# A change to a kernel

A Trainium2 kernel in raw Bass. Each change is traced through the code before it is run; then its result is given, and at the end why.

## The inputs

From the reference program:

~~~python
kernel_name = 'mk_decoder_preln_d2_seqx_r8_7e9d53'
~~~

The reference program's inputs, by name, type and shape:

~~~text
x: float32 [64, 64, 128]
ctx_1024: float32 [64, 64, 128]
L0_attn_log_Lam_real: float32 [64]
L0_attn_Lam_imag: float32 [64]
L0_attn_B_real: float32 [64, 128]
L0_attn_B_imag: float32 [64, 128]
L0_attn_C_real: float32 [128, 64]
L0_attn_C_imag: float32 [128, 64]
L0_attn_D: float32 [128]
L0_attn_log_dt: float32 [1]
L0_attn_W_out: float32 [128, 128]
L0_attn_b_out: float32 [128]
L0_ffn_centroids: float32 [8, 128]
L0_ffn_routing_bias: float32 [8]
L0_ffn_Wfc_r: float32 [8, 512, 128]
L0_ffn_Wproj_r: float32 [8, 128, 512]
L0_ffn_Wfc_sh: float32 [2, 512, 128]
L0_ffn_Wproj_sh: float32 [2, 128, 512]
L1_attn_Wq: float32 [512, 128]
L1_attn_Wk: float32 [512, 128]
L1_attn_Wv: float32 [1024, 128]
L1_attn_Wg: float32 [1024, 128]
L1_attn_Wo: float32 [128, 1024]
L1_attn_gn_weight: float32 [1024]
L1_attn_gn_bias: float32 [1024]
L1_xattn_wq: float32 [128, 128]
L1_xattn_bq: float32 [128]
L1_xattn_wk: float32 [128, 128]
L1_xattn_bk: float32 [128]
L1_xattn_wv: float32 [128, 128]
L1_xattn_bv: float32 [128]
L1_ffn_Wg: float32 [128, 8]
L1_ffn_bg: float32 [8]
L1_ffn_W1: float32 [8, 128, 512]
L1_ffn_b1: float32 [8, 512]
L1_ffn_W2: float32 [8, 512, 128]
L1_ffn_b2: float32 [8, 128]
~~~

## The kernel

This version passes the check below. Parts that the changes do not touch are left out, as marked.

~~~python
from contextlib import ExitStack
import math
import numpy as np
import concourse.bass as bass
from concourse import mybir
F32 = mybir.dt.float32
F32R = mybir.dt.float32r
I32 = mybir.dt.int32
ACT = mybir.ActivationFunctionType
ALU = mybir.AluOpType
AXIS = mybir.AxisListType
P = 128
D = 128
BATCH, SEQ = 64, 64
TOKENS = BATCH * SEQ
TILES = TOKENS // P
EPS = 1e-5
def need(eng, sem, value):
    if isinstance(value, int) and value <= 0:
        return
    eng.wait_ge(sem, value)
def skewed(eng, items, depth, step, unroll=2, peeled=1, between=None):
# ... lines 23 to 33 left out
class Program:
    def __init__(self, nc, ctx, dram, out):
        self.nc, self.ctx, self.dram, self.out = nc, ctx, dram, out
        self.stored = ctx.enter_context(nc.semaphore("stored"))
        self.phase_ctx, self.phase_sems = None, []
        self.landed = [[ctx.enter_context(nc.semaphore(f"rows_landed{k}")), 0] for k in range(24)]
        self.gathered = [[ctx.enter_context(nc.semaphore(f"rows_gathered{k}")), 0] for k in range(8)]
        self.X = self.sbuf("X", [P, TILES, D])
        self.stats = self.sbuf("stats", [P, TILES, 6])
        self.mean = self.sbuf("mean", [P, TILES])
        self.rstd = self.sbuf("rstd", [P, TILES])
        self.var = self.sbuf("var", [P, TILES])
        self.minus_half = self.sbuf("minus_half", [P, TILES])
        self.ident = self.sbuf("ident", [P, P])
        self.kT = self.sbuf("kT", [D, TOKENS])
        self.v_twice = self.sbuf("v_twice", [P, BATCH, D])
    def sem(self, name):
        handle = self.phase_ctx.enter_context(self.nc.semaphore(name))
        self.phase_sems.append(handle.num)
        return handle
    def transfer_sems(self, held, counts):
        sems, bases = [h[0] for h in held], [h[1] for h in held]
        for k, count in enumerate(counts):
            held[k][1] += 16 * count
        return sems, bases
    def run(self, phase):
# ... lines 60 to 62 left out
        numbers = sorted(self.phase_sems)
        starts = [n for n in numbers if n - 1 not in numbers]
        ends = [n + 1 for n in numbers if n + 1 not in numbers]
        with self.nc.Block() as block:
            @block.sync
            def _(sp):
                for low, high in zip(starts, ends):
                    sp.sem_clear(range(low, high))
    def sbuf(self, name, shape, dt=F32, ctx=None):
        return (ctx or self.ctx).enter_context(self.nc.sbuf_tensor(name, shape, dt))
    def banks(self, name, ctx):
        return [ctx.enter_context(self.nc.psum_tensor(f"{name}_bank{b}", [P, 512], F32)) for b in range(8)]
FIRST = 8
def row_statistics(g, name, sync=None, vector=None, split=False, tensor=None):
    nc = g.nc
    with ExitStack() as ctx:
        diff = g.sbuf(f"{name}_ln_diff", [P, TILES], ctx=ctx)
        var, minus_half, now = g.var, g.minus_half, FIRST if split else TILES
        step = g.sem(f"{name}_ln_stat_step")
        var_ready = g.sem(f"{name}_ln_var_ready")
        filled = g.sem(f"{name}_ln_minus_half_filled")
        rstd_ready = g.sem(f"{name}_ln_rstd_ready")
        st = g.stats
        with nc.Block() as block:
            @block.vector
            def _(dve):
# ... lines 89 to 100 left out
            if sync:
                @block.sync
                def _(sp):
                    sync(sp)
            if tensor:
                @block.tensor
                def _(pe):
                    tensor(pe)
            @block.gpsimd
            def _(pool):
                pool.memset(minus_half[:], -0.5).then_inc(filled, 1)
                pool.wait_ge(filled, 1)
                pool.wait_ge(var_ready, 1)
                pool.tensor_tensor(g.rstd[:, 0:now], var[:, 0:now], minus_half[:, 0:now], ALU.pow)\
                    .then_inc(rstd_ready, 1)
# ... lines 116 to 121 stand in the diff
STATES = 64
TWO_PI_HI = 201.0 / 32.0
# ... lines 124 to 129 left out
def ssm_tables(g, t):
    nc, dram = g.nc, g.dram
    with ExitStack() as ctx:
        def sb(name, shape, dt=F32):
            return g.sbuf(f"ssm_{name}", shape, dt, ctx)
# ... lines 135 to 146 left out
        step = g.sem("ssm_table_step")
# ... lines 148 to 151 left out
        with nc.Block() as block:
            @block.sync
            def _(sp):
# ... lines 155 to 161 left out
            def _(act):
# ... lines 163 to 185 left out
            def _(dve):
                done = [0]
                def seq(ins):
                    done[0] += 1
                    ins.then_inc(step, 1)
                    dve.wait_ge(step, done[0])
# ... lines 192 to 261 left out
        def sb(name, shape):
            return g.sbuf(f"ssm_{name}", shape, ctx=ctx)
        t = {"x_loaded": [g.sem(f"x_loaded{i}") for i in range(4)]}
        for name, shape in (("cos", [P, SEQ]), ("sin", [P, SEQ]), ("decay", [P, GT // SEQ, SEQ]),
                            ("u_cos", [D, P]), ("u_sin", [D, P]), ("w_cos", [P, D]), ("w_sin", [P, D]),
                            ("w_skip", [D, D]), ("b_out", [P, D])):
# ... lines 268 to 281 left out
        S = {k: g.sem(f"ssm_{k}") for k in names}
        batch = lambda ap: ap.rearrange("p (b t) -> p b t", t=SEQ)
        over = lambda ap: ap.unsqueeze(1).to_broadcast([P, GT // SEQ, SEQ])
        N = GROUPS
# ... lines 286 to 354 left out
                def transpose(s):
                    pe.wait_ge(S["xn_ready"], s + 1)
                    need(pe, S["xnT_ready"], s - 1)
                    for j in range(GROUP):
                        last = pe.transpose(bank_t[s % 2][:, j * P:(j + 1) * P], xn[s % 2][:, j, :], g.ident[:])
                    last.then_inc(S["xnT_in_psum"], 1)
# ... lines 361 to 382 left out
HEADS, HEAD = 16, 8
# ... lines 384 to 391 left out
    def __init__(self, g, ctx):
        self.g = g
        self.ctxT = [g.sbuf(f"kv_ctxT{k}", [D, OCT, SEQ], ctx=ctx) for k in range(2)]
        self.wk, self.wv = g.sbuf("kv_wk", [D, D], ctx=ctx), g.sbuf("kv_wv", [D, D], ctx=ctx)
        self.bk = g.sbuf("kv_bk", [D, 1], ctx=ctx)
        self.bank_k = [ctx.enter_context(g.nc.psum_tensor(f"kv_k_psum{k}", [P, 512], F32)) for k in range(2)]
        self.bank_v = [ctx.enter_context(g.nc.psum_tensor(f"kv_v_psum{k}", [P, QUAD, D], F32)) for k in range(2)]
        self.weights = g.sem("kv_weights_loaded")
        self.loaded = [g.sem(f"kv_context_loaded{k}") for k in range(2)]
        self.done, self.copied = g.sem("kv_products_done"), g.sem("kv_copied")
    def sync(self, sp, between):
        dram = self.g.dram
# ... lines 404 to 409 left out
        skewed(sp, OCTS, 0, step, between=between)
# ... lines 411 to 424 left out
        skewed(pe, QUADS, 0, step, 4, peeled=2, between=between)
# ... lines 426 to 436 left out
def attention(g, name, projected):
    nc, dram, kT, v_twice = g.nc, g.dram, g.kT, g.v_twice
    with ExitStack() as ctx:
        def sb(n, shape):
            return g.sbuf(f"{name}_{n}", shape, ctx=ctx)
# ... lines 442 to 458 left out
        bank_s = [ctx.enter_context(nc.psum_tensor(f"{name}_scores{k}", [P, HEADS, SEQ], F32)) for k in range(2)]
# ... lines 460 to 467 left out
        S = {k: g.sem(f"{name}_{k}") for k in names}
# ... lines 469 to 471 left out
        N, UNROLL = TILES, 2 * OTILES
# ... lines 473 to 489 left out
        def warm(pe, count):
            for _ in range(count):
                pe.transpose(bank_x[:, 2 * P:3 * P], g.ident[:], g.ident[:])
        row_statistics(g, name, load_first, clear_first, tensor=lambda pe: warm(pe, 32))
# ... lines 494 to 692 left out
def retention_phase(g):
    nc, dram = g.nc, g.dram
    with ExitStack() as ctx:
        def sb(n, shape):
            return g.sbuf(f"ret_{n}", shape, ctx=ctx)
        def ring(n, shape, size=2):
            return [sb(f"{n}{k}", shape) for k in range(size)]
        H, HP, W = R_HEADS, R_HEADS // 2, R_HEADS * R_VAL
# ... lines 701 to 716 left out
        var, rstd = ring("var", [P, H]), ring("rstd", [P, H])
        minus_half = sb("minus_half", [P, H])
# ... lines 719 to 727 left out
        S = {k: g.sem(f"ret_{k}") for k in names}
        N, UNROLL = TILES, 4
# ... lines 730 to 736 left out
        def load(sp):
            for dst, src in ((wv, "ret_wv"), (wqk, "ret_wqk"), (cos, "ret_cos"), (sin, "ret_sin"),
                             (decay, "ret_decay"), (wg, "ret_wg"), (wo, "ret_wo"), (gn_w, "ret_gn_w"),
                             (gn_b, "ret_gn_b")):
                sp.dma_start(dst[:], dram[src]).then_inc(S["loaded"], 16)
# ... lines 742 to 755 left out
                        pool.tensor_tensor(rstd[b][:], var[b][:], minus_half[:], ALU.pow).then_inc(S["rstd_ready"], 1)
# ... lines 757 to 1029 left out
EXPERTS, FFN = 8, 512
FT = FFN // P
BIG = 1.0e38
TOP_K = 2
GTILES = GROUP
# ... lines 1035 to 1042 stand in the diff
        size = min(sizes[min(len(lots), len(sizes) - 1)], count - first)
        lots.append((first, size))
        first += size
    return lots
class SharedExperts:
    def __init__(self, g, name, ctx, spec, f, bank_h, bank_y):
        self.g, self.spec, self.f, self.bank_h, self.bank_y = g, spec, f, bank_h, bank_y
        self.hidden = [g.sbuf(f"{name}_hidden{k}", [P, FT, GT], ctx=ctx) for k in range(2)]
        self.up_done, self.hidden_ready = g.sem(f"{name}_up_done"), g.sem(f"{name}_hidden_ready")
        self.down_done, self.y_added = g.sem(f"{name}_down_done"), g.sem(f"{name}_y_added")
    def tensor(self, pe, first, last, between=None):
        f = self.f
        for u in range(first, last + 1):
            if u < last:
                group, e = u // 2, u % 2
                for j in range(FT):
                    need(pe, self.hidden_ready, FT * (u - 1) + j + 1)
# ... lines 1060 to 1065 stand in the diff
                pe.wait_ge(self.hidden_ready, FT * (m + 1))
                if e == 0:
                    need(pe, self.y_added, n - 1)
                for t in range(GTILES):
                    for j in range(FT):
                        done = pe.matmul(self.bank_y[n % 2][:, t * D:(t + 1) * D],
                                         self.hidden[e][:, j, t * P:(t + 1) * P], f["w_down"][:, e, j, :],
                                         start=(e == 0 and t == 0 and j == 0),
# ... lines 1074 to 1080 stand in the diff
                act.wait_ge(self.up_done, FT * u + j + 1)
                need(act, self.down_done, u - 1)
                self.g.nc.scalar.activation(self.hidden[u % 2][:, j, :], self.bank_h[j][:], self.spec["gelu"])\
                    .then_inc(self.hidden_ready, 1)
            if between:
                between(u)
    def vector(self, dve, n):
        dve.wait_ge(self.down_done, 2 * (n + 1))
        x = self.g.X[:, GTILES * n:GTILES * (n + 1), :]
        dve.tensor_tensor(x, self.bank_y[n % 2][:].rearrange("p (t d) -> p t d", d=D), x, ALU.add)\
            .then_inc(self.y_added, 1)
class Turn:
    def __init__(self, g, name, ctx):
        self.cell = g.sbuf(f"{name}_turn_cell", [P, 1], ctx=ctx)
        self.done = g.sem(f"{name}_turn_done")
        self.source, self.taken = g.ident, 0
    def __call__(self, pool, *waits):
        need(pool, self.done, self.taken)
        for sem, value in waits:
            need(pool, sem, value)
        pool.tensor_tensor(self.cell[:], self.source[:, 0:1], self.source[:, 0:1], ALU.add).then_inc(self.done, 1)
# ... lines 1102 to 1116 stand in the diff
        pair, slots = sb("weights", [P, TOP_K, TILES]), sb("slots", [P, TOP_K, TILES], I32)
        w_up, w_down = sb("w_up", [D, E, FFN]), sb("w_down", [P, E, FT, D])
        owner, source = sb("owner", [1, M], I32), sb("source", [P, M], I32)
        xn, xnT = sb("xn", [P, TILES, D]), sb("xnT", [D, TOKENS])
        x_in = xn
        weight = [pair[:, n, :] for n in range(TOP_K)]
        if biased:
# ... lines 1124 to 1135 stand in the diff
        top, rec = sb("top", [P, TILES]), sb("rec", [P, TILES])
# ... lines 1137 to 1147 stand in the diff
        y_out = [sb(f"y_out{k}", [P, STORED, D]) for k in range(Y_RING)]
        rows = [h[:].rearrange("p n t d -> p t n d") for h in hot_row]
        bank = g.banks(name, ctx)
        bank_l = bank[4][:, 0:TILES * EXPERTS].rearrange("p (t e) -> p t e", e=EXPERTS)
        bank_p, bank_c = (bank[5][:, 256 * k:256 * k + 256].rearrange("p (t e) -> p t e", e=EXPERTS) for k in range(2))
        bank_s = bank[4] if E0 else bank[6]
        bank_x, bank_h, bank_y = bank[2:4], bank[0:2], bank[4:6]
# ... lines 1155 to 1161 stand in the diff
        stored = [g.sem(f"{name}_y_stored{k}") for k in range(Y_RING)]
        added = [g.sem(f"{name}_added{n}") for n in range(TOP_K)]
# ... lines 1164 to 1175 stand in the diff
        if biased:
            weight_loads += [(b_up[:], dram[spec["b_up"]]), (b_down[:], dram[spec["b_down"]].partition_broadcast(P))]
        def load(sp):
            for dst, src in loads:
                sp.dma_start(dst, src).then_inc(S["loaded"], 16)
            for dst, src in weight_loads:
                sp.dma_start(dst, src).then_inc(S["weights_loaded"], 16)
        def owner_of(kind, tile):
            _, (value,) = nc.values_load_multi_w_load_instructions(
# ... lines 1185 to 1204 stand in the diff
                if spec["last"]:
                    for m in range(GROUPS):
                        sp.wait_ge(added[1], GTILES * (m + 1))
                        sp.dma_start(g.out.rearrange("(i p) d -> p i d", p=P)[:, GTILES * m:GTILES * (m + 1), :],
                                     g.X[:, GTILES * m:GTILES * (m + 1), :]).then_inc(g.stored, 16)
                    sp.wait_ge(g.stored, 16 * GROUPS)
# ... lines 1211 to 1220 stand in the diff
                        x = g.X[:, GTILES * q:GTILES * (q + 1), :]
# ... lines 1222 to 1228 stand in the diff
                            waits += [(S["xn_added"], GROUPS)]
                    turn(pool, *waits)
                    for s in range(begin, begin + size):
                        pool.indirect_dma_start(
# ... lines 1233 to 1241 stand in the diff
                            tile = GTILES * m + t
                            pool.indirect_dma_start(
                                out=rows[m % 2][:, t, n, :], out_offset=None, in_=slots_y[part][:, :],
                                in_offset=bass.IndirectOffsetOnAxis(ap=slots[:, n, tile:tile + 1], axis=0))\
                                .then_inc(gathered[m], 16)
            @block.vector
            def _(dve):
                done = [0]
                def seq(ins):
# ... lines 1251 to 1259 stand in the diff
                dve.wait_ge(S["logits_in_psum"], TILES)
                seq(dve.tensor_tensor(logit[:], bank_l, per_token(gate_b), ALU.add))
# ... lines 1262 to 1271 left out
                dve.tensor_tensor(both[:], first[:], second[:], ALU.add).then_inc(S["both_ready"], 1)
# ... lines 1273 to 1275 left out
                if spec["kind"] == "sigmoid":
                    dve.wait_ge(S["exp_out"], 1)
# ... lines 1278 to 1282 left out
                    dve.tensor_tensor(pair[:], pair[:], top[:].unsqueeze(1).to_broadcast([P, TOP_K, TILES]),
                                      ALU.subtract).then_inc(S["exp_in"], 1)
                else:
# ... lines 1286 to 1303 stand in the diff
                    before_it = part * EXPERTS
                    seq(dve.tensor_scalar(tile_end[:, experts_of(part)], tile_end[:, experts_of(part)],
                                          tile_end[:, before_it - 1:before_it], None, ALU.subtract))
                seq(dve.tensor_tensor(offset[:], tile_end[:], tiles[:], ALU.subtract))
                seq(dve.scalar_tensor_tensor(out=offset[:], in0=offset[:], scalar=float(P), in1=earlier[:],
                                             op0=ALU.mult, op1=ALU.subtract))
                seq(dve.tensor_tensor(running[:], running[:], per_tile[:], ALU.subtract))
# ... lines 1311 to 1319 stand in the diff
                seq(dve.tensor_scalar(row_int[:], slots[:], P - 1, None, ALU.bitwise_and))
                seq(dve.tensor_scalar(tile_int[:], slots[:], 7, None, ALU.logical_shift_right))
                seq(dve.tensor_copy(row_of[:], row_int[:]))
                seq(dve.tensor_copy(tile_of[:], tile_int[:]))
# ... lines 1324 to 1355 stand in the diff
                    dve.wait_ge(S["exp_out"], 2)
                else:
# ... lines 1358 to 1371 left out
                dve.wait_ge(S["owner_ready"], parts)
                held = {}
                for s in range(M + 2):
                    if biased and s < M:
# ... lines 1376 to 1387 stand in the diff
                                          b_up[:, bass.ds(held[m], 1), :].unsqueeze(3).to_broadcast(shape), ALU.add)\
                            .then_inc(S["biased"], 1)
                    m = s - 2
# ... lines 1391 to 1397 stand in the diff
                        if biased:
                            ins = dve.tensor_tensor(out, y, b_down[:, bass.ds(held.pop(m), 1), :], ALU.add)
                        else:
# ... lines 1401 to 1424 stand in the diff
                            dve.bn_stats(g.stats[:, GTILES * m + t, :], g.X[:, GTILES * m + t, :])
            @block.scalar
            def _(act):
# ... lines 1428 to 1431 left out
                if spec["kind"] == "sigmoid":
                    act.wait_ge(S["step"], 1)
# ... lines 1434 to 1451 left out
                for s in range(M + 1):
# ... lines 1453 to 1455 left out
                    if m >= 0:
                        act.wait_ge(S["biased"] if biased else S["up_done"], m + 1)
                        need(act, S["y_in_psum"], m - 1)
                        nc.scalar.activation(hidden[m % 2][:].rearrange("p j t -> p (j t)"),
                                             before_gelu[m % 2][:].rearrange("p j t -> p (j t)") if biased
                                             else bank_h[m % 2][:], spec["gelu"]).then_inc(S["hidden_ready"], 1)
                if shared:
# ... lines 1463 to 1468 stand in the diff
                        pe.wait_ge(S["xn_ready"], s + 1)
                        need(pe, S["xnT_ready"], s - 3)
                        pe.transpose(bank[s % 4][:, 0:P], xn[:, s, :], g.ident[:]).then_inc(S["xnT_in_psum"], 1)
                    m = s - 2
                    if m >= 0:
                        pe.wait_ge(S["xnT_ready"], m + 1)
                        pe.matmul(bank_l[:, m, :], xnT[:, m * P:(m + 1) * P], gate_w[:], start=True, stop=True)\
# ... lines 1476 to 1533 stand in the diff
                                             w_down[:, bass.ds(expert + E0, 1), j, :],
# ... lines 1535 to 1550 stand in the diff
    attention(g, "a0", False)
def xattn1(g):
    attention(g, "a1", True)
PHASES = (ssm_phase, xattn0, ffn0, retention_phase, xattn1, ffn1)
def launch_inputs(inputs):
    a = {k: np.ascontiguousarray(v) for k, v in inputs.items()}
    flip = lambda m: np.ascontiguousarray(m.T)
    out = {
        "x": a["x"].reshape(TOKENS, D),
        "ident": np.eye(P, dtype=np.float32),
        "time_row": np.tile(np.arange(SEQ, dtype=np.float32), (P, 1)),
# ... lines 1562 to 1577 left out
        "rank": np.tile(np.arange(EXPERTS, 0, -1, dtype=np.float32), (P, 1)),
# ... lines 1579 to 1585 left out
        "f1_down": a["L1_ffn_W2"].reshape(EXPERTS, FT, P, D).transpose(2, 0, 1, 3),
# ... lines 1587 to 1593 stand in the diff
        "ret_wv": flip(a["L1_attn_Wv"]).reshape(D, R_HEADS, R_VAL),
# ... lines 1595 to 1606 left out
def kernel(**inputs):
# ... lines 1608 to 1611 left out
    dram = {k: nc.dram_tensor(f"in_{k}", a.shape, mybir.dt.from_np(a.dtype), kind="ExternalInput").ap()
# ... lines 1613 to 1617 left out
~~~

## The check

Each version is built for the chip and then run in the instruction-level simulator with its race detector on. The run must end, and the outputs must be finite and agree with the reference within bounds. A version can fail by a data race, a semaphore race, a deadlock, NaN or inf, wrong values, a read of memory that it has not written, or a refusal by the build. The simulator fills memory that was never written with NaN and refuses most reads of bytes that still belong to an earlier tile. The race detector takes semaphore waits and drains, with what follows from them, as order. Queue order serves between TensorE's matmuls and transposes, except in the row-tile case below; on another engine it does not order a compute instruction's write after an earlier compute instruction's read, whatever the distance. It also counts as data races, when nothing orders them, two engines on one PSUM bank and 32-partition quadrant, reads included; two matmuls from different row tiles of one tiling mode into one bank and quadrant; and two Pool instructions in which different Q7 cores both read or both write the same 16 partitions, the cores being counted from each operand's start partition. A wait on an engine's compute instruction covers its earlier compute instructions. Most reads of SBUF or PSUM bytes last written under another tensor's name are refused, padding included.

## Change 1, to the kernel above

~~~diff
--- before.py
+++ after.py
@@ -116,6 +116,34 @@
 def rest_of_rstd(g, pool, ready):
     pool.tensor_tensor(g.rstd[:, FIRST:TILES], g.var[:, FIRST:TILES], g.minus_half[:, FIRST:TILES], ALU.pow)\
         .then_inc(ready, 1)
+class RowStatistics:
+    def __init__(self, g, name, ctx):
+        self.g, self.diff = g, g.sbuf(f"{name}_ln_diff", [P, TILES], ctx=ctx)
+        self.step, self.var_ready = g.sem(f"{name}_ln_stat_step"), g.sem(f"{name}_ln_var_ready")
+        self.filled, self.rstd_ready = g.sem(f"{name}_ln_minus_half_filled"), g.sem(f"{name}_ln_rstd_ready")
+    def vector(self, dve):
+        g, st, var, diff = self.g, self.g.stats, self.g.var, self.diff
+        dve.tensor_tensor(g.mean[:], st[:, :, 1], st[:, :, 4], ALU.add)
+        dve.tensor_tensor(diff[:], st[:, :, 1], st[:, :, 4], ALU.subtract)
+        dve.tensor_tensor(var[:], st[:, :, 2], st[:, :, 5], ALU.add).then_inc(self.step, 1)
+        dve.wait_ge(self.step, 1)
+        dve.tensor_scalar(g.mean[:], g.mean[:], 0.5, None, ALU.mult)
+        dve.tensor_tensor(diff[:], diff[:], diff[:], ALU.mult)
+        dve.tensor_scalar(var[:], var[:], 1.0 / D, EPS, ALU.mult, ALU.add).then_inc(self.step, 1)
+        dve.wait_ge(self.step, 2)
+        dve.scalar_tensor_tensor(out=var[:], in0=diff[:], scalar=0.25, in1=var[:],
+                                 op0=ALU.mult, op1=ALU.add).then_inc(self.var_ready, 1)
+    def gpsimd(self, pool):
+        g = self.g
+        pool.memset(g.minus_half[:], -0.5).then_inc(self.filled, 1)
+        pool.wait_ge(self.filled, 1)
+        pool.wait_ge(self.var_ready, 1)
+        for tiles in (slice(0, FIRST), slice(FIRST, TILES)):
+            pool.tensor_tensor(g.rstd[:, tiles], g.var[:, tiles], g.minus_half[:, tiles], ALU.pow)\
+                .then_inc(self.rstd_ready, 1)
+    def wait(self, eng, tile):
+        if tile in (0, FIRST):
+            eng.wait_ge(self.rstd_ready, 1 if tile < FIRST else 2)
 GROUP = 4
 GROUPS = TILES // GROUP
 GT = GROUP * P
@@ -1035,8 +1063,8 @@
 STORED, Y_RING = 2, 4
 W_RING = 3
 FIRST_UNITS = 6
-def slot_tiles(parts):
-    return (TOP_K * TOKENS // parts + EXPERTS * (P - 1)) // P
+def slot_tiles(token_tiles):
+    return (TOP_K * token_tiles * P + EXPERTS * (P - 1)) // P
 def in_lots(count, sizes):
     lots, first = [], 0
     while first < count:
@@ -1060,6 +1088,8 @@
                     pe.matmul(self.bank_h[j][:], f["w_up"][:, e, j * P:(j + 1) * P],
                               f["xnT"][:, group * GT:(group + 1) * GT], start=True, stop=True)\
                         .then_inc(self.up_done, 1)
+            if between:
+                between(u, "up")
             m = u - 1
             if m >= first:
                 n, e = m // 2, m % 2
@@ -1074,7 +1104,7 @@
                                          stop=(e == 1 and t == GTILES - 1 and j == FT - 1))
                 done.then_inc(self.down_done, 1)
             if between:
-                between(u)
+                between(u, "down")
     def scalar(self, act, first, last, between=None):
         for u in range(first, last):
             for j in range(FT):
@@ -1102,15 +1132,22 @@
         self.taken += 1
 def ffn_phase(g, name, spec):
     nc, dram = g.nc, g.dram
-    biased, E0, parts = spec["b_up"] is not None, spec["shared"], spec["parts"]
-    E, N, PTILES, V = E0 + EXPERTS, slot_tiles(spec["parts"]), TILES // spec["parts"], spec["parts"] * EXPERTS
-    M, PGROUPS = parts * N, GROUPS // parts
+    biased, E0, part_tiles = spec["b_up"] is not None, spec["shared"], spec["part_tiles"]
+    parts, E, PM = len(part_tiles), E0 + EXPERTS, max(part_tiles)
+    V = parts * EXPERTS
+    counts = [slot_tiles(t) for t in part_tiles]
+    M, NM = sum(counts), max(counts)
+    start = [sum(counts[:part]) for part in range(parts + 1)]
+    first_tile = [sum(part_tiles[:part]) for part in range(parts + 1)]
+    first_group = [t // GTILES for t in first_tile]
+    part_of = [part for part in range(parts) for _ in range(counts[part])]
     RING = TILES
-    lots = [(part * N + first, size) for part in range(parts)
-            for first, size in in_lots(N, (1, 1, 2, 4) if part == 0 else (4,))]
-    lot_of = {first + t: n for n, (first, size) in enumerate(lots) for t in range(size)}
-    stores = [(part, first, size) for part in range(parts) for first, size in in_lots(N, (STORED,))]
-    store_of = {part * N + first + t: n for n, (part, first, size) in enumerate(stores) for t in range(size)}
+    lots = [(start[part] + begin, size) for part in range(parts)
+            for begin, size in in_lots(counts[part], (1, 1, 2, 4) if part == 0 else (4,))]
+    lot_of = {begin: n for n, (begin, _) in enumerate(lots)}
+    stores = [(part, begin, size) for part in range(parts) for begin, size in in_lots(counts[part], (STORED,))]
+    store_of = {start[part] + begin + t: n for n, (part, begin, size) in enumerate(stores) for t in range(size)}
+    stores_of = [sum(1 for part, _, _ in stores if part < upto) for upto in range(parts + 1)]
     with ExitStack() as ctx:
         def sb(n, shape, dt=F32):
             return g.sbuf(f"{name}_{n}", shape, dt, ctx=ctx)
@@ -1124,12 +1161,12 @@
             b_up, b_down = sb("b_up", [P, EXPERTS, FT]), sb("b_down", [P, EXPERTS, D])
             before_gelu = [sb(f"before_gelu{k}", [P, FT, P]) for k in range(2)]
         xn_rows = nc.dram_tensor(f"{name}_xn_rows", (TOKENS, D), F32, kind="Internal").ap()
-        slots_y = [nc.dram_tensor(f"{name}_slots_y{part}", (N * P, D), F32, kind="Internal").ap()
-                   for part in range(parts)]
-        by_token, by_expert = [P, TILES, EXPERTS], [P, V, PTILES]
+        slots_y = [nc.dram_tensor(f"{name}_slots_y{part}", (counts[part] * P, D), F32,
+                                  kind="Internal").ap() for part in range(parts)]
+        by_token, by_expert = [P, TILES, EXPERTS], [P, V, PM]
         gate_w, gate_b = sb("gate_w", [D, EXPERTS]), sb("gate_b", [P, EXPERTS])
         rank, before, all_ones = sb("rank", [P, EXPERTS]), sb("before", [P, P]), sb("all_ones", [P, P])
-        tile_starts, tile_numbers = sb("tile_starts", [P, TILES]), sb("tile_numbers", [P, N])
+        tile_starts, tile_numbers = sb("tile_starts", [P, TILES]), sb("tile_numbers", [P, NM])
         row_numbers, token_rows = sb("row_numbers", [P, P]), sb("token_rows", [P, TILES])
         logit, key, score, both = sb("logit", by_token), sb("key", by_token), sb("score", by_token), sb("both", by_token)
         first, second, place = sb("first", by_token), sb("second", by_token), sb("place", by_token)
@@ -1137,11 +1174,11 @@
         ones_row, per_tile, running, over = (sb(k, by_expert) for k in ("ones_row", "per_tile", "running", "over"))
         earlier, count, tiles = sb("earlier", [P, V]), sb("count", [P, V]), sb("tiles", [P, V])
         tile_end, offset = sb("tile_end", [P, V]), sb("offset", [P, V])
-        ended, tile_owner = sb("ended", [1, N, EXPERTS]), sb("tile_owner", [1, N])
+        ended, tile_owner = sb("ended", [1, NM, EXPERTS]), sb("tile_owner", [1, NM])
         row_of, tile_of = (sb(k, [P, TOP_K, TILES]) for k in ("row_of", "tile_of"))
         row_int, tile_int = (sb(k, [P, TOP_K, TILES], I32) for k in ("row_int", "tile_int"))
         hot_row = [sb(f"hot_row{k}", [P, TOP_K, GTILES, P]) for k in range(2)]
-        hot_tile = [sb(f"hot_tile{k}", [P, TOP_K, GTILES, N]) for k in range(2)]
+        hot_tile = [sb(f"hot_tile{k}", [P, TOP_K, GTILES, NM]) for k in range(2)]
         xT = [sb(f"xT{k}", [D, P]) for k in range(2)]
         w_tile = [sb(f"w_tile{k}", [D, FFN]) for k in range(W_RING)]
         hidden = [sb(f"hidden{k}", [P, FT, P]) for k in range(2)]
@@ -1155,7 +1192,7 @@
         shared = SharedExperts(g, f"{name}_s", ctx, spec, {"w_up": w_up, "w_down": w_down, "xnT": xnT},
                                bank[0:4], bank[6:8]) if E0 else None
         names = ("loaded", "weights_loaded", "xn_ready", "xnT_in_psum", "xnT_ready", "logits_in_psum", "step", "exp_in",
-                 "exp_out", "both_ready", "counts_in_psum", "constants_set", "rstd_ready", "rows_stored", "xn_added",
+                 "exp_out", "both_ready", "counts_in_psum", "constants_set", "rows_stored", "xn_added",
                  "owner_ready", "hot_ready", "hot_used", "source_ready", "xT_in_psum", "xT_ready",
                  "w_ready", "up_done", "biased", "hidden_ready", "y_in_psum", "y_ready")
         S = {k: g.sem(f"{name}_{k}") for k in names}
@@ -1164,12 +1201,11 @@
         landed, landed_base = g.transfer_sems(g.landed, [size for _, size in lots])
         gathered, gathered_base = g.transfer_sems(g.gathered, [TOP_K * GTILES] * GROUPS)
         turn = Turn(g, name, ctx)
-        h_read = S["biased"] if biased else S["hidden_ready"]
         bc = lambda ap: ap[:].unsqueeze(2).to_broadcast(by_token)
         per_token = lambda ap: ap[:].unsqueeze(1).to_broadcast(by_token)
         loads = [(gate_w[:], dram[spec["gate_w"]]), (gate_b[:], dram[spec["gate_b"]].to_broadcast([P, EXPERTS])),
                  (rank[:], dram["rank"]), (before[:], dram["before"]), (tile_starts[:], dram["tile_starts"]),
-                 (tile_numbers[:], dram["tile_numbers"][:, 0:N]), (row_numbers[:], dram["row_numbers"]),
+                 (tile_numbers[:], dram["tile_numbers"][:, 0:NM]), (row_numbers[:], dram["row_numbers"]),
                  (token_rows[:], dram["token_rows"])]
         n_loads = len(loads)
         weight_loads = [(w_up[:], dram[spec["w_up"]]), (w_down[:], dram[spec["w_down"]])]
@@ -1185,20 +1221,34 @@
                 owner[0:1, tile:tile + 1], engines=(kind,), min_val=0, max_val=EXPERTS - 1,
                 skip_runtime_bounds_check_because="a minimum with EXPERTS - 1 bounds them")
             return value
+        def add_rows(dve, m, quarter):
+            n, half = quarter // 2, quarter % 2
+            if quarter == 0:
+                dve.wait_ge(gathered[m], gathered_base[m] + 16 * TOP_K * GTILES)
+                if shared:
+                    dve.wait_ge(shared.y_added, m + 1)
+            elif quarter == 2:
+                dve.wait_ge(added[0], GTILES * (m + 1))
+            for t in (2 * half, 2 * half + 1):
+                tile = GTILES * m + t
+                x = g.X[:, tile, :]
+                dve.scalar_tensor_tensor(out=x, in0=rows[m % 2][:, t, n, :], scalar=pair[:, n, tile:tile + 1], in1=x,
+                                         op0=ALU.mult, op1=ALU.add).then_inc(added[n], 1)
         def stores_done(eng, upto):
             for k in range(Y_RING):
                 need(eng, stored[k], 16 * len(range(k, upto, Y_RING)))
-        row_statistics(g, name, load, split=True)
+        statistics = RowStatistics(g, name, ctx)
         with nc.Block() as block:
             @block.sync
             def _(sp):
+                load(sp)
                 by_partition = xn_rows.rearrange("(p t) d -> p t d", t=TILES)
                 for q in range(GROUPS):
                     sp.wait_ge(S["xn_ready"], GTILES * (q + 1))
                     sp.dma_start(by_partition[:, GTILES * q:GTILES * (q + 1), :], xn[:, GTILES * q:GTILES * (q + 1), :])\
                         .then_inc(S["rows_stored"], 16)
                 for n, (part, begin, size) in enumerate(stores):
-                    sp.wait_ge(S["y_ready"], part * N + begin + size)
+                    sp.wait_ge(S["y_ready"], start[part] + begin + size)
                     sp.dma_start(slots_y[part].rearrange("(j p) d -> p j d", p=P)[:, begin:begin + size, :],
                                  y_out[n % Y_RING][:, 0:size, :]).then_inc(stored[n % Y_RING], 16)
                 sp.wait_ge(S["rows_stored"], 16 * GROUPS)
@@ -1211,10 +1261,11 @@
                 stores_done(sp, len(stores))
             @block.gpsimd
             def _(pool):
-                rest_of_rstd(g, pool, S["rstd_ready"])
+                statistics.gpsimd(pool)
                 pool.memset(all_ones[:], 1.0).then_inc(S["constants_set"], 1)
                 pool.memset(ones_row[:], 1.0).then_inc(S["constants_set"], 1)
                 pool.memset(earlier[:], 0.0).then_inc(S["constants_set"], 1)
+                pool.memset(per_tile[:], 0.0).then_inc(S["constants_set"], 1)
                 if spec["plus_xn"]:
                     for q in range(GROUPS):
                         pool.wait_ge(S["xn_ready"], GTILES * (q + 1))
@@ -1222,7 +1273,7 @@
                         pool.tensor_tensor(x, x, xn[:, GTILES * q:GTILES * (q + 1), :], ALU.add)\
                             .then_inc(S["xn_added"], 1)
                 for n, (begin, size) in enumerate(lots):
-                    waits = [(S["source_ready"], begin // N + 1), (S["xT_in_psum"], begin + size - RING)]
+                    waits = [(S["source_ready"], part_of[begin] + 1), (S["xT_in_psum"], begin + size - RING)]
                     if n == 0:
                         waits += [(S["rows_stored"], 16 * GROUPS)]
                         if spec["plus_xn"]:
@@ -1233,9 +1284,9 @@
                             out=x_in[:, s % RING, :], out_offset=None, in_=xn_rows[:, :],
                             in_offset=bass.IndirectOffsetOnAxis(ap=source[:, s:s + 1], axis=0)).then_inc(landed[n], 16)
                 for m in range(GROUPS):
-                    part = m // PGROUPS
-                    if m % PGROUPS == 0:
-                        stores_done(pool, len(stores) * (part + 1) // parts)
+                    part = max(p for p in range(parts) if first_group[p] <= m)
+                    if m in first_group:
+                        stores_done(pool, stores_of[part + 1])
                     turn(pool, (added[1], GTILES * (m - 1)), (S["hot_used"], GROUPS))
                     for t in range(GTILES):
                         for n in range(TOP_K):
@@ -1251,9 +1302,9 @@
                     done[0] += 1
                     ins.then_inc(S["step"], 1)
                     dve.wait_ge(S["step"], done[0])
+                statistics.vector(dve)
                 for s in range(TILES):
-                    if s == FIRST:
-                        dve.wait_ge(S["rstd_ready"], 1)
+                    statistics.wait(dve, s)
                     dve.tensor_scalar(xn[:, s, :], g.X[:, s, :], g.mean[:, s:s + 1], g.rstd[:, s:s + 1],
                                       ALU.subtract, ALU.mult).then_inc(S["xn_ready"], 1)
                 dve.wait_ge(S["loaded"], 16 * n_loads)
@@ -1286,18 +1337,18 @@
                     dve.tensor_tensor(place[:], logit[:], bc(top), ALU.subtract).then_inc(S["exp_in"], 1)
                     dve.wait_ge(S["exp_out"], 1)
                 dve.wait_ge(S["counts_in_psum"], 1)
-                dve.wait_ge(S["constants_set"], 3)
+                dve.wait_ge(S["constants_set"], 4)
                 experts_of = lambda part: slice(part * EXPERTS, (part + 1) * EXPERTS)
-                tiles_of = lambda part: slice(part * PTILES, (part + 1) * PTILES)
+                tiles_of = lambda part: slice(first_tile[part], first_tile[part + 1])
                 for part in range(parts):
-                    seq(dve.tensor_copy(per_tile[:, experts_of(part), :],
+                    seq(dve.tensor_copy(per_tile[:, experts_of(part), 0:part_tiles[part]],
                                         bank_c[:, tiles_of(part), :].rearrange("p t e -> p e t")))
                 flat = lambda ap: ap[:].rearrange("p e t -> p (e t)")
                 seq(dve.tensor_tensor_scan(flat(running), flat(ones_row), flat(per_tile), 0.0, ALU.mult, ALU.add))
-                seq(dve.tensor_copy(earlier[:, 1:V], running[:, 0:V - 1, PTILES - 1]))
-                seq(dve.tensor_tensor(count[:], running[:, :, PTILES - 1], earlier[:], ALU.subtract))
+                seq(dve.tensor_copy(earlier[:, 1:V], running[:, 0:V - 1, PM - 1]))
+                seq(dve.tensor_tensor(count[:], running[:, :, PM - 1], earlier[:], ALU.subtract))
                 seq(dve.tensor_tensor(over[:], count[:].unsqueeze(2).to_broadcast(by_expert),
-                                      tile_starts[:, 0:PTILES].unsqueeze(1).to_broadcast(by_expert), ALU.is_gt))
+                                      tile_starts[:, 0:PM].unsqueeze(1).to_broadcast(by_expert), ALU.is_gt))
                 seq(dve.tensor_reduce(tiles[:], over[:], AXIS.X, ALU.add))
                 seq(dve.tensor_tensor_scan(tile_end[:], flat(ones_row)[:, 0:V], tiles[:], 0.0, ALU.mult, ALU.add))
                 for part in range(parts - 1, 0, -1):
@@ -1311,9 +1362,10 @@
                 for part in range(parts):
                     at = logit[:, tiles_of(part), :]
                     seq(dve.tensor_tensor(at, bank_p[:, tiles_of(part), :],
-                                          running[:, experts_of(part), :].rearrange("p e t -> p t e"), ALU.add))
+                                          running[:, experts_of(part), 0:part_tiles[part]].rearrange("p e t -> p t e"),
+                                          ALU.add))
                     seq(dve.tensor_tensor(at, at, offset[:, experts_of(part)].unsqueeze(1)
-                                          .to_broadcast([P, PTILES, EXPERTS]), ALU.add))
+                                          .to_broadcast([P, part_tiles[part], EXPERTS]), ALU.add))
                 for n, one_hot in enumerate((first, second)):
                     total(rec[:], logit, one_hot)
                     seq(dve.tensor_copy(slots[:, n, :], rec[:]))
@@ -1324,32 +1376,36 @@
                 def hot(q):
                     b, at = q % 2, slice(GTILES * q, GTILES * (q + 1))
                     need(dve, S["hot_used"], q - 1)
-                    shape = [P, TOP_K, GTILES, N]
-                    seq(dve.tensor_tensor(hot_tile[b][:], tile_numbers[:].unsqueeze(1).unsqueeze(1).to_broadcast(shape),
+                    N = counts[max(p for p in range(parts) if first_group[p] <= q)]
+                    shape, out = [P, TOP_K, GTILES, N], hot_tile[b][:, :, :, 0:N]
+                    seq(dve.tensor_tensor(out, tile_numbers[:, 0:N].unsqueeze(1).unsqueeze(1).to_broadcast(shape),
                                           tile_of[:, :, at].unsqueeze(3).to_broadcast(shape), ALU.is_equal))
-                    dve.tensor_tensor(hot_tile[b][:], hot_tile[b][:],
-                                      token_rows[:, at].unsqueeze(1).unsqueeze(3).to_broadcast(shape), ALU.mult)
+                    dve.tensor_tensor(out, out, token_rows[:, at].unsqueeze(1).unsqueeze(3).to_broadcast(shape),
+                                      ALU.mult)
                     shape = [P, TOP_K, GTILES, P]
                     dve.tensor_tensor(hot_row[b][:], row_numbers[:].unsqueeze(1).unsqueeze(1).to_broadcast(shape),
                                       row_of[:, :, at].unsqueeze(3).to_broadcast(shape), ALU.is_equal)\
                         .then_inc(S["hot_ready"], 1)
                 def sources(part):
-                    dve.wait_ge(S["hot_used"], PGROUPS * (part + 1))
-                    dve.tensor_copy(source[:, part * N:(part + 1) * N], bank_s[:, 0:N]).then_inc(S["source_ready"], 1)
+                    dve.wait_ge(S["hot_used"], first_group[part + 1])
+                    dve.tensor_copy(source[:, start[part]:start[part + 1]], bank_s[:, 0:counts[part]])\
+                        .then_inc(S["source_ready"], 1)
                 def add_shared(m):
                     dve.wait_ge(S["xn_added"], m + 1)
                     shared.vector(dve, m)
                 if shared:
                     add_shared(0)
-                for q in range(PGROUPS):
+                for q in range(first_group[1]):
                     hot(q)
-                shape = [1, N, EXPERTS]
                 for part in range(parts):
-                    seq(dve.tensor_tensor(ended[:], tile_end[0:1, experts_of(part)].unsqueeze(1).to_broadcast(shape),
-                                          tile_numbers[0:1, :].unsqueeze(2).to_broadcast(shape), ALU.is_le))
-                    seq(dve.tensor_reduce(tile_owner[:], ended[:], AXIS.X, ALU.add))
-                    seq(dve.tensor_scalar(tile_owner[:], tile_owner[:], float(EXPERTS - 1), None, ALU.min))
-                    dve.tensor_copy(owner[:, part * N:(part + 1) * N], tile_owner[:]).then_inc(S["owner_ready"], 1)
+                    N = counts[part]
+                    shape, numbers = [1, N, EXPERTS], tile_numbers[0:1, 0:N].unsqueeze(2)
+                    seq(dve.tensor_tensor(ended[:, 0:N, :], tile_end[0:1, experts_of(part)].unsqueeze(1).to_broadcast(shape),
+                                          numbers.to_broadcast(shape), ALU.is_le))
+                    seq(dve.tensor_reduce(tile_owner[:, 0:N], ended[:, 0:N, :], AXIS.X, ALU.add))
+                    seq(dve.tensor_scalar(tile_owner[:, 0:N], tile_owner[:, 0:N], float(EXPERTS - 1), None, ALU.min))
+                    dve.tensor_copy(owner[:, start[part]:start[part + 1]], tile_owner[:, 0:N])\
+                        .then_inc(S["owner_ready"], 1)
                     dve.wait_ge(S["owner_ready"], part + 1)
                 sources(0)
                 if spec["kind"] == "sigmoid":
@@ -1376,12 +1432,10 @@
                         held[s] = owner_of(mybir.EngineType.DVE, s)
                     if s < M:
                         dve.wait_ge(S["xT_in_psum"], s + 1)
-                        need(dve, S["up_done"], s - 1)
                         dve.tensor_copy(xT[s % 2][:], bank_x[s % 2][:, 0:P]).then_inc(S["xT_ready"], 1)
                     m = s - 1
                     if biased and 0 <= m < M:
                         dve.wait_ge(S["up_done"], m + 1)
-                        need(dve, S["hidden_ready"], m - 1)
                         shape = [P, 1, FT, P]
                         dve.tensor_tensor(before_gelu[m % 2][:].unsqueeze(1),
                                           bank_h[m % 2][:].rearrange("p (o j t) -> p o j t", o=1, t=P),
@@ -1391,7 +1445,7 @@
                     if 0 <= m < M:
                         dve.wait_ge(S["y_in_psum"], m + 1)
                         n = store_of[m]
-                        at = (m % N) - stores[n][1]
+                        at = m - start[stores[n][0]] - stores[n][1]
                         if at == 0:
                             need(dve, stored[n % Y_RING], 16 * (n // Y_RING))
                         y, out = bank_y[m % 2][:, 0:D].unsqueeze(1), y_out[n % Y_RING][:, at:at + 1, :]
@@ -1401,24 +1455,18 @@
                             ins = dve.tensor_copy(out, y)
                         ins.then_inc(S["y_ready"], 1)
                     if parts > 1 and s in HOT_LATER:
-                        hot(PGROUPS + HOT_LATER.index(s))
+                        hot(first_group[1] + HOT_LATER.index(s))
                         if s == HOT_LATER[-1]:
                             sources(1)
-                for m in range(GROUPS):
+                    if parts > 1:
+                        for m, begin in enumerate(ADDED_AT):
+                            if s in range(begin, begin + 4):
+                                add_rows(dve, m, s - begin)
+                for m in range(len(ADDED_AT) if parts > 1 else 0, GROUPS):
                     if shared and m >= FIRST_UNITS // 2:
                         add_shared(m)
-                    dve.wait_ge(gathered[m], gathered_base[m] + 16 * TOP_K * GTILES)
-                    for n in range(TOP_K):
-                        if n:
-                            dve.wait_ge(added[0], GTILES * (m + 1))
-                        elif shared:
-                            dve.wait_ge(shared.y_added, m + 1)
-                        for t in range(GTILES):
-                            tile = GTILES * m + t
-                            x = g.X[:, tile, :]
-                            dve.scalar_tensor_tensor(out=x, in0=rows[m % 2][:, t, n, :],
-                                                     scalar=pair[:, n, tile:tile + 1], in1=x,
-                                                     op0=ALU.mult, op1=ALU.add).then_inc(added[n], 1)
+                    for quarter in range(4):
+                        add_rows(dve, m, quarter)
                     if not spec["last"]:
                         dve.wait_ge(added[1], GTILES * (m + 1))
                         for t in range(GTILES):
@@ -1463,6 +1511,10 @@
                     shared.scalar(act, FIRST_UNITS, 2 * GROUPS)
             @block.tensor
             def _(pe):
+                def warm(count):
+                    for _ in range(count):
+                        pe.transpose(bank[7][:, 0:P], g.ident[:], g.ident[:])
+                warm(WARM_START)
                 pe.wait_ge(S["loaded"], 16 * n_loads)
                 for s in range(TILES + 2):
                     if s < TILES:
@@ -1476,58 +1528,59 @@
                             .then_inc(S["logits_in_psum"], 1)
                 def prefix():
                     pe.wait_ge(S["both_ready"], 1)
-                    pe.wait_ge(S["constants_set"], 3)
+                    pe.wait_ge(S["constants_set"], 4)
                     pe.matmul(bank_p, before[:], both[:], start=True, stop=True)
                     pe.matmul(bank_c, all_ones[:], both[:], start=True, stop=True).then_inc(S["counts_in_psum"], 1)
                 def collect(q):
                     pe.wait_ge(S["hot_ready"], q + 1)
-                    if q % PGROUPS == 0:
-                        need(pe, S["source_ready"], q // PGROUPS)
+                    part = max(p for p in range(parts) if first_group[p] <= q)
+                    if q == first_group[part]:
+                        need(pe, S["source_ready"], part)
                     for n in range(TOP_K):
                         for t in range(GTILES):
-                            opens = q % PGROUPS == 0 and n == 0 and t == 0
-                            closes = q % PGROUPS == PGROUPS - 1 and n == TOP_K - 1 and t == GTILES - 1
-                            last = pe.matmul(bank_s[:, 0:N], hot_row[q % 2][:, n, t, :], hot_tile[q % 2][:, n, t, :],
-                                             start=opens, stop=closes)
+                            opens = q == first_group[part] and n == 0 and t == 0
+                            closes = q == first_group[part + 1] - 1 and n == TOP_K - 1 and t == GTILES - 1
+                            last = pe.matmul(bank_s[:, 0:counts[part]], hot_row[q % 2][:, n, t, :],
+                                             hot_tile[q % 2][:, n, t, 0:counts[part]], start=opens, stop=closes)
                     last.then_inc(S["hot_used"], 1)
                 pe.wait_ge(S["weights_loaded"], 16 * len(weight_loads))
                 if shared:
-                    COLLECT = {3: (0, 1), 4: (2, 3, 4), 5: (5, 6, 7)}
-                    def between(unit):
-                        if unit == 1:
+                    COLLECT = {(3, "up"): (0,), (3, "down"): (1,), (4, "up"): (2, 3), (4, "down"): (4, 5),
+                               (5, "up"): (6,), (5, "down"): (7,)}
+                    def between(*place):
+                        if place == (1, "up"):
                             prefix()
-                        for q in COLLECT.get(unit, ()):
+                        for q in COLLECT.get(place, ()):
                             collect(q)
                     shared.tensor(pe, 0, FIRST_UNITS, between)
                 else:
                     prefix()
-                    for q in range(PGROUPS):
+                    warm(WARM_COUNT)
+                    for q in range(first_group[1]):
                         collect(q)
-                    for _ in range(WARM_UP):
-                        pe.transpose(bank[7][:, 0:P], g.ident[:], g.ident[:])
+                    warm(WARM_UP)
                 pe.wait_ge(S["owner_ready"], parts)
                 held = {}
                 for s in range(M + 2):
                     if s < M:
-                        held[s] = owner_of(mybir.EngineType.PE, s)
-                        n = lot_of[s]
-                        pe.wait_ge(landed[n], landed_base[n] + 16 * lots[n][1])
-                        need(pe, S["xT_ready"], s - 1)
+                        if s in lot_of:
+                            n = lot_of[s]
+                            pe.wait_ge(landed[n], landed_base[n] + 16 * lots[n][1])
                         pe.transpose(bank_x[s % 2][:, 0:P], x_in[:, s % RING, :], g.ident[:])\
                             .then_inc(S["xT_in_psum"], 1)
                     m = s - 1
                     if 0 <= m < M:
                         pe.wait_ge(S["xT_ready"], m + 1)
                         pe.wait_ge(S["w_ready"], m + 1)
-                        need(pe, h_read, m - 1)
                         for j in range(FT):
                             last = pe.matmul(bank_h[m % 2][:, j * P:(j + 1) * P],
                                              w_tile[m % W_RING][:, j * P:(j + 1) * P], xT[m % 2][:], start=True, stop=True)
+                            if j == 1:
+                                held[m] = owner_of(mybir.EngineType.PE, m)
                         last.then_inc(S["up_done"], 1)
                     m = s - 2
                     if 0 <= m < M:
                         pe.wait_ge(S["hidden_ready"], m + 1)
-                        need(pe, S["y_ready"], m - 1)
                         expert = held.pop(m)
                         for j in range(FT):
                             last = pe.matmul(bank_y[m % 2][:, 0:D].unsqueeze(1), hidden[m % 2][:, j, :],
@@ -1535,16 +1588,17 @@
                                              start=(j == 0), stop=(j == FT - 1))
                         last.then_inc(S["y_in_psum"], 1)
                     if parts > 1 and s - 1 in HOT_LATER:
-                        collect(PGROUPS + HOT_LATER.index(s - 1))
+                        collect(first_group[1] + HOT_LATER.index(s - 1))
                 if shared:
                     shared.tensor(pe, FIRST_UNITS, 2 * GROUPS)
-HOT_LATER = (4, 9, 14, 19)
-WARM_UP = 24
+HOT_LATER = (4, 10, 16)
+ADDED_AT = (63, 69, 75)
+WARM_START, WARM_COUNT, WARM_UP = 28, 60, 40
 def ffn0(g):
-    ffn_phase(g, "f0", dict(kind="sigmoid", plus_xn=True, parts=1, last=False, shared=2, gelu=ACT.Gelu, gate_w="f0_gate_w",
+    ffn_phase(g, "f0", dict(kind="sigmoid", plus_xn=True, part_tiles=(32,), last=False, shared=2, gelu=ACT.Gelu, gate_w="f0_gate_w",
                             gate_b="L0_ffn_routing_bias", w_up="f0_up", w_down="f0_down", b_up=None))
 def ffn1(g):
-    ffn_phase(g, "f1", dict(kind="softmax", plus_xn=False, parts=2, last=True, shared=0, gelu=ACT.Gelu_apprx_tanh,
+    ffn_phase(g, "f1", dict(kind="softmax", plus_xn=False, part_tiles=(20, 12), last=True, shared=0, gelu=ACT.Gelu_apprx_tanh,
                             gate_w="L1_ffn_Wg", gate_b="L1_ffn_bg", w_up="f1_up", w_down="f1_down",
                             b_up="L1_ffn_b1", b_down="L1_ffn_b2"))
 def xattn0(g):
@@ -1587,7 +1641,7 @@
         "L1_ffn_b1": a["L1_ffn_b1"].reshape(EXPERTS, FT, P).transpose(2, 0, 1), "L1_ffn_b2": a["L1_ffn_b2"],
         "before": np.triu(np.ones((P, P), np.float32), 1),
         "tile_starts": np.tile(P * np.arange(TILES, dtype=np.float32), (P, 1)),
-        "tile_numbers": np.tile(np.arange(slot_tiles(1), dtype=np.float32), (P, 1)),
+        "tile_numbers": np.tile(np.arange(slot_tiles(TILES), dtype=np.float32), (P, 1)),
         "row_numbers": np.tile(np.arange(P, dtype=np.float32), (P, 1)),
         "token_rows": np.arange(TOKENS, dtype=np.float32).reshape(P, TILES),
         "ret_wqk": flip(np.concatenate([a["L1_attn_Wq"], a["L1_attn_Wk"]])),
~~~

### Trace

1. The diff, hunk by hunk.
 - `RowStatistics` moves the statistics into the main block: `g.stats`, `g.mean`, `g.var`, `g.rstd`, `diff`, four semaphores.
 - `slot_tiles` takes token tiles.
 - `SharedExperts.tensor` calls `between` twice per unit.
 - `ffn_phase` gets uneven `part_tiles`, `counts`, `start`, `first_group`, `part_of`, `stores_of`; `lot_of` holds lot starts only.
 - `per_tile`, `hot_tile`, `ended`, `tile_owner`, `tile_numbers` use PM or NM; `per_tile` gets a memset; `constants_set` goes to 4.
 - `add_rows` is partly placed inside the f1 tile loop at `ADDED_AT`.
 - Warm transposes go to `bank[7]`.
 - In the tile loop, waits on `up_done` and `hidden_ready` (DVE) and on `xT_ready`, `h_read`, `y_ready` (PE) are removed; `owner_of` for PE moves between matmuls.
 - `HOT_LATER` gets three entries.

2. Statistics. The DVE waits `step` 1 before it rereads mean, diff and var, and `step` 2 before the last var. Pool waits `filled` and `var_ready`, then increments `rstd_ready` twice in order. The DVE waits 1 at tile 0 and 2 at tile 8. The mean halving precedes the instruction that gives `step` 2, so it is covered. Each `rstd` slice has its wait.

3. Counts. f0: (8192 + 1016) // 128 = 71. f1: (5120 + 1016) // 128 = 47 and (3072 + 1016) // 128 = 31, so M = 78, NM = 47, `start` = [0, 47, 78], `first_group` = [0, 5, 8]. f1 lots: part 0 gives 3 + 11 = 14, part 1 gives 8, 22 in all against 24 `landed` semaphores; f0 has 20. Stores are 24 + 16, `stores_of` = [0, 24, 40]. Pool waits for 24 at m = 0 and 40 at m = 5. These fit.

4. Is padding in `per_tile` defined? For part 1, columns 12 to 19 are not copied, but `pool.memset(per_tile[:], 0.0)` and `wait_ge(S["constants_set"], 4)` precede the scan. `running[:, :, PM - 1]` then carries the total through zeros, and `tile_starts[:, 0:PM]` counts up to 20 tiles. `hot` writes columns 0:N and `collect` reads 0:counts[part] with the same part. Values and coverage agree.

5. Can the later groups lock? DVE at s = 4 issues `hot(5)`, PE collects 5 at its s = 5 after `source_ready` 1. At s = 16 the DVE waits `hot_used` 8; PE at s = 17 needs `xT_ready` 17 and `hidden_ready` 16, both fed by DVE work earlier in its s = 16. No cycle.

6. `add_rows` in f1: m = 0 at s = 63..66 waits `gathered[0]`, which needs 24 stores (y tiles to 46, DVE s = 48) and the last lot's `xT_in_psum` 46. Pool's m = 2 waits `added[1]` 4, reached at s = 66; DVE asks for it at s = 75. m = 3 needs 8, reached at s = 72. The tail takes m = 3..7. Quarter 2 waits `added[0]` before rewriting X. This closes.

7. Warm transposes read `g.ident`, kept from the start, and write `bank[7]`. In f0 that bank is later `shared.bank_y[1]`, written by the same TensorE queue. Nothing reads the warm output. The extra SBUF is about 2 KiB.

8. Shared order in f0. The prefix moves to (1, "up") and uses bank 5; shared units use banks 0-3 and 6-7. `add_shared(0)` needs `down_done` 2, given at u = 2, and `collect(0)` follows at (3, "up"). No block.

9. Removed wait before `xT[s % 2]` is rewritten. Its last reader is the up matmul s-2, in PE iteration s-1. The DVE waits `xT_in_psum` s+1, whose transpose is issued after that matmul; a wait covers earlier instructions. Closed for all s < M.

10. Removed PE wait before the transpose into `bank_x[s % 2]`. The reader is DVE copy s-2. PE iteration s-1 waited `xT_ready` at m + 1 = s-1. Closed.

11. Removed `h_read` and the DVE's `hidden_ready`. `bank_h[m % 2]` and `before_gelu[m % 2]` were last read for tile m-2. PE iteration m runs the down step of m-2 after `hidden_ready` m-1, then iteration m+1 writes the bank. In f1 the activation waited `biased` m-1, and the DVE's own `up_done` m+1 wait carries the same order to `before_gelu`. Closed.

12. Removed `need(pe, S["y_ready"], m - 1)`. Down step m writes `bank_y[m % 2]` in PE iteration m+2; the DVE reads y of m-2 in its iteration m. What else orders them? In a middle trip, m = 30: PE iteration 32 first does the up step for 31 with `xT_ready` 32. That copy is in DVE iteration 31, after y 28 in iteration 30. So the read is covered.

13. Last trip in f0, M = 71, m = 70, PE iteration s = 72. Its up step would be m = 71, and `0 <= m < M` skips it. The last `xT_ready` wait was 71, in iteration 71: it covers DVE copy 70, the first instruction of DVE iteration 70. Within that same iteration the y step for m = 68 comes after the copy:
`y, out = bank_y[m % 2][:, 0:D].unsqueeze(1), ...`, then `tensor_copy(out, y)`.
So `xT_ready` 71 does not cover the read of y 68 from bank 4, and down step 70 writes bank 4.

14. Does the remaining wait help? PE waits `hidden_ready` 71. In f0 `biased` is false, so the activation waits `S["up_done"]` 71 and `y_in_psum` 69, both TensorE increments. Neither passes through the DVE's y copy. `w_ready` 71 was waited on before up 70; its producer stands in left-out lines, while the printed DVE loop has no increment of it. No collect follows in f0, since parts is 1. The read's own signal is `y_ready` 69, and PE no longer waits on `y_ready`.

15. The same trip in f1, M = 78: `hidden_ready` 78 follows `biased` 78, issued in DVE iteration 78, after y 75 in iteration 77. The bias path closes it there; f0 lacks that path.

16. In time, y 68 can start once `y_in_psum` 69 rises, before up 70 and its activation, so values would normally be right. Order by time is not order by semaphore. The Trainium skill's PSUM page asks for a guard by bank and quadrant between engines; here a DVE read and a TensorE write of bank 4, same partitions, have none.

17. Other f0 ends: shared unit 6 rewrites banks 0-3 after `hidden_ready` 71 and `xT_ready` 71, which cover the last readers. PE's `held[m]` is set in iteration m+1 and popped in m+2.

18. Weighing. Tables, counts, statistics and the interleaved adds close. One fault stands: the last down matmul of f0 against the DVE copy of y 68, unordered on every schedule as far as the printed lines show. The residual doubt is an unseen wait in the activation lines that happens to pass through the DVE. The forecast is a data race on PSUM bank 4.

Verdict before the run: it fails with a data race (chance of passing: 21 in 100).

### Result

The version failed with a data race.

~~~text
PsumBankConflict: PSUM bank conflict (core 0): PE WRITE(f0_bank4) and the earlier DVE READ(f0_bank4) both use PSUM bank 4, partitions 0-31, and nothing orders them: the earlier instruction is DVE instruction #619 and engine PE is only synchronized with DVE instructions through #618.
Prior Instruction I-3947 : DVE TensorCopy wait:S[f0_y_stored2]>=128 out=[dt.float32@f0_y_out2_set:[[256, 128], [1, 128]]] in=[dt.float32@f0_bank4_set:[[512, 128], [1, 128]]]  update:S[f0_y_ready]++1
Current Instruction I-8804 :  PE Matmult out=[dt.float32@f0_bank4_set:[[512, 128], [1, 128]]] in=[dt.float32@f0_w_down_set:R[PE_tmp_8802][[5120, 128], [1, 128]], dt.float32@f0_hidden0_set:[[512, 128], [1, 128]]] start_tensor_calc=True stop_tensor_calc=False tile_size=(128, 128) tile_position=(0, 0) 
~~~

## Trying a fix

Step 13 found this fault. I-3947 is the copy of y 68: `f0_y_stored2` 128 gives store 34. I-8804 is down step 70. PE is synchronized through DVE #618, one short of #619. Only the last trip needs the removed `y_ready` 69; earlier trips get `xT_ready`.

~~~diff
--- before.py
+++ after.py
@@ -1582,4 +1582,6 @@
                     if 0 <= m < M:
                         pe.wait_ge(S["hidden_ready"], m + 1)
+                        if m == M - 1:
+                            need(pe, S["y_ready"], m - 1)
                         expert = held.pop(m)
                         for j in range(FT):
~~~

`y_ready` 69 comes from the DVE copy of y 68 itself, so bank 4 is read before down step 70 writes it. That copy needs `y_in_psum` 69 and a free `y_out2`, neither of which needs down step 70, so no deadlock follows. In f1 the same wait asks for 76, already implied. The main risk is a fault hidden behind this one, in the shared units of f0 or the interleaved adds of f1, which retrace cleanly. Chance of passing: 84 in 100.

The patched version passed the check.

The pass bears the cause out: the added wait is all that differs, and in f0 it orders exactly the pair that the message names. The patched version was not run on a chip.

## Why change 1 failed

Two engines on one PSUM bank and quadrant need an order, by the check and by the Trainium skill's PSUM page. Before the change, `need(pe, S["y_ready"], m - 1)` gave it on every trip that writes over an earlier y tile, from m = 2 on.

A chip is exposed too: the DVE copy also waits on a DMA store, and the page says PSUM neither arbitrates nor stalls. How often the two meet on a chip was not measured.

The trace in hindsight. The forecast was right. Steps 13 and 14 decided it: the skipped up step at s = 72, and a `hidden_ready` path without the DVE.

One step is false. Step 16 says "y 68 can start once `y_in_psum` 69 rises". Tile 68 opens store 34 (`at == 0`), so the DVE also waits for `stored[2]` to reach 128, as the message prints; a slow store can hold the read back while PE goes on.

The result settles the doubt about left-out wait lines for the activation and `w_ready`: nothing in them orders that copy before the write. Step 15's clearing of f1 is tested alone by neither run: the failing one is reported in f0, and the patched version adds its wait in f1 too, at s = 79 for 76. By the printed code that wait is already implied by `biased` 78.

To carry over. When a pipelined loop loses a wait because another stage's wait implies it, run the drain trips by hand: where the stage that carries the implied order is skipped, find what still orders the last write to each reused buffer or PSUM bank after its reader.
